# A change to a kernel

A Trainium2 kernel in raw Bass. Each change is traced through the code before it is run; then its result is given, and at the end why.

## The inputs

From the reference program:

~~~python
kernel_name = 'mk_xattn_ffn_d4_seqx_r8_39cdc7'
~~~

The reference program's inputs, by name, type and shape:

~~~text
x: float32 [8, 256, 128]
ctx_2048: float32 [8, 256, 256]
mask_BxS2_if0: int32 [8, 256]
mask_BxS2_fk1: float32 [8, 256]
L0_xattn_Wq: float32 [128, 1024]
L0_xattn_Wkv: float32 [256, 2048]
L0_xattn_null_kv: float32 [2, 64]
L0_xattn_Wout: float32 [1024, 128]
L0_xattn_ln_scale: float32 [128]
L0_xattn_ln_bias: float32 [128]
L0_ffn_W_r: float32 [128, 128]
L0_ffn_W_k: float32 [128, 128]
L0_ffn_W_v: float32 [128, 128]
L0_ffn_mu_r: float32 [128]
L0_ffn_mu_k: float32 [128]
L1_xattn_W_in: float32 [128, 128]
L1_xattn_b_in: float32 [128]
L1_xattn_g_res: float32 [128]
L1_xattn_g_init: float32 [256]
L1_ffn_weight: float32 [128, 128]
L1_ffn_aux_weight1: float32 [128, 128]
L1_ffn_aux_weight2: float32 [128, 128]
L1_ffn_bias: float32 [128]
L2_xattn_w_qkv: float32 [384, 128]
L2_xattn_w_proj: float32 [128, 128]
L2_xattn_b_proj: float32 [128]
L2_ffn_router_w: float32 [8, 128]
L2_ffn_w1_w: float32 [8, 512, 128]
L2_ffn_w1_b: float32 [8, 512]
L2_ffn_w2_w: float32 [8, 128, 512]
L2_ffn_w2_b: float32 [8, 128]
L2_ffn_wg_w: float32 [8, 512, 128]
L2_ffn_wg_b: float32 [8, 512]
L3_xattn_W_src: float32 [256, 256]
L3_xattn_b_src: float32 [256]
L3_xattn_W_tgt: float32 [128, 128]
L3_xattn_b_tgt: float32 [128]
L3_xattn_W_out: float32 [128, 256]
L3_xattn_b_out: float32 [128]
L3_ffn_router_w: float32 [128, 8]
L3_ffn_router_b: float32 [8]
L3_ffn_sw1: float32 [128, 256]
L3_ffn_sb1: float32 [256]
L3_ffn_sw2: float32 [256, 128]
L3_ffn_sb2: float32 [128]
L3_ffn_rw1: float32 [8, 128, 256]
L3_ffn_rb1: float32 [8, 256]
L3_ffn_rw2: float32 [8, 256, 128]
L3_ffn_rb2: float32 [8, 128]
~~~

## The kernel

This version passes the check below. Parts that the changes do not touch are left out, as marked.

~~~python
from contextlib import ExitStack
import numpy as np
import concourse.bass as bass
from concourse import mybir
F32 = mybir.dt.float32
F32R = mybir.dt.float32r
BF16 = mybir.dt.bfloat16
I32 = mybir.dt.int32
ALU = mybir.AluOpType
ACT = mybir.ActivationFunctionType
AX = mybir.AxisListType
P = 128
B, T, D = 8, 256, 128
CTX = 256
PAIRS = B // 2
TT = T // P
NT = 2 * TT
N = 2 * T
EPS = 1e-5
EPS_OUT = 1e-6
GH = 4
RING = 3
H0, D0 = 16, 64
H2, D2 = 16, 8
H3, D3 = 8, 16
NE = 8
F2 = 512
FT2 = F2 // P
F3 = 256
FT3 = F3 // P
E3 = NE + 1
NEG = -1.0e30
SLOT2, SLOT3 = 32, 64
MASKROW = 48
MROW = P - 1
class Attn:
    def __init__(self, name, groups_of_batch, halves, scale, srow):
        self.name, self.gpb, self.halves, self.scale, self.srow = name, groups_of_batch, halves, scale, srow
        self.groups = 2 * groups_of_batch
        self.items = GH * halves
        self.keys = 2 * P * halves
A0 = Attn("L0", H0 // GH, 1, float(D0) ** -0.5, D0)
A2 = Attn("L2", H2 // GH, 2, float(D2) ** -0.5, MROW)
A3 = Attn("L3", H3 // GH, 1, float(D3) ** -0.5, MROW)
def order(a):
    for q in range(2):
        yield "project", 0, q
        yield "take", 0, q
    for q in range(2):
        yield "split", 0, q
    yield "before", 0, 0
    yield from (("scores", 0, c) for c in range(GH))
    yield "project", 1, 0
    yield "take", 1, 0
    yield "turn", 0, 0
    yield "project", 1, 1
    yield "take", 1, 1
    for q in range(2):
        yield "split", 1, q
    late = []
    for u in range(a.groups):
        near, far = u + 1 < a.groups, u + 2 < a.groups
        for k in range(4):
            if near and k < 2:
                yield "scores", u + 1, 2 * k
            if far and k == 3:
                yield "project", u + 2, 1
            if near and k == 2:
                yield "turn", u + 1, 0
            for n in range(k * a.items // 4, (k + 1) * a.items // 4):
                yield "exp", u, n
                if n == k * a.items // 4:
                    if near and k < 2:
                        yield "scores", u + 1, 2 * k + 1
                    if far and k == 2:
                        yield "take", u + 2, 0
                if late and (late[0][0] != "values" or n % GH == 1):
                    yield late.pop(0)
                    if late and late[0][0] == "tail" and late[0][2] == 0:
                        yield late.pop(0)
                if n % GH == GH - 1:
                    late.append(("values", u, n // GH))
                    if n == a.items - 1 and u % a.gpb == a.gpb - 1:
                        late += [("tail", u // a.gpb, phase) for phase in range(3)]
            if far and k == 1:
                yield "project", u + 2, 0
            if far and k == 2:
                yield "split", u + 2, 0
            if far and k == 3:
                yield "take", u + 2, 1
                yield "split", u + 2, 1
    yield from late
EARLY = [("wq0", H0 * D0), ("ident", P), ("wk0", 2 * H0 * D0), ("wv0", 2 * H0 * D0),
         ("tri", 2 * T), ("decay", 2 * T), ("iota", T), ("srow", 2), ("nkcol", 1), ("esum", 4 * 32),
         ("nullv", H0 // 2 * P), ("wout0", H0 // 2 * D), ("sel0", H0 // 2 * P), ("wcT", D),
         ("a1", D), ("a2", D)]
LATE = [("wr", D), ("wk", D), ("wv", D), ("mu", 2), ("win", D), ("gres", 1),
        ("wq2", 4 * P), ("wk2", 4 * P), ("perm2", 4 * P), ("wv2", D), ("wp2", 2 * D), ("rt2", NE),
        ("bg2", NE * FT2), ("b12", NE * FT2), ("gb", 9), ("b2e", D), ("etri", NE * NE),
        ("wq3", 4 * P), ("wk3", 2 * 4 * P), ("bq3", 4), ("bk3", 4), ("msel", 4), ("wv3", 2 * D),
        ("wox3", D), ("wo3", 2 * D), ("rt3", NE), ("fw1", E3 * F3), ("fb1", E3 * FT3),
        ("fw2", E3 * FT3 * D), ("fb2", D)]
ROWS = [("nk", D0), ("ls0", D), ("lb0", D), ("ginit", D), ("bin", D), ("bff1", D), ("bp2", D),
        ("bv3", D), ("bo3", D), ("rb3", NE), ("sb2", D)]
SCRATCH = ("tri", "nullv", "wcT", "a1", "a2")
def signals():
    s = {}
    s.update(w_early=0, w_late=0, rows=0, pl=0, pre_dve=0, pre_pe=0, pre_act=0, pre_pool=0)
# ... lines 109 to 112 left out
    s.update(p_ss=1, p_rp=1, p_hp=1, p_eq=1, p_bd=1, p_bds=1, p_pb=1, p_g=1, p_dep=1, p_deps=1,
             p_pd=1, p_pds=1)
    for a in (A0, A2, A3):
        g, n = a.groups, a.name
        s.update({f"{n}proj": 2 * g, f"{n}score": 8 * g, f"{n}max": 8 * g, f"{n}mt": g, f"{n}mte": g,
                  f"{n}mrow": 16 * g, f"{n}st": a.items * g, f"{n}p": a.items * g,
                  f"{n}pv": a.halves * g})
    s.update(L0act=2 * 2 * A0.groups, L0qkr=2 * A0.groups, L0v=8, L0ve=8, L0o=A0.groups, L0oe=A0.groups,
             L0nul=2, L0pn=2, L0rr=2, L0r=8, L0rm=8, L0y=2, L0ys=2, L0yr=2, L0yx=2, L0init=1, xlb=1)
    s.update(f_a=1, f_r=1, f_k=1, f_rp=1, f_kp=1, f_th=1, f_kr=1, f_ka=1, f_v=1)
# ... lines 123 to 125 left out
    s.update(L3tm=2 * A3.groups, L3bp=2 * A3.groups,
             L3k=2 * A3.groups, L3q=GH * A3.groups, L3v=1, L3vt=1, L3ve=1, L3mask=1, L3xb=1)
    for n in ("L2", "L3"):
        s.update({f"{n}oe": 2, f"{n}tn": 2, f"{n}on": 2, f"{n}tb": 2, f"{n}ont": 2, f"{n}y": 2,
                  f"{n}yx": 2})
# ... lines 131 to 135 left out
    s.update(w_in0=64, w_in1=64, sb2x=1)
    return s
def program(nc, t, steps):
    sig = signals()
    sig.update(dve=steps[0], pool=steps[1])
    made = {}
    with ExitStack() as ctx:
        def sb(name, shape, dt=F32, where=None):
            return (where or ctx).enter_context(nc.sbuf_tensor(name + "_sb", shape, dt))
        S = {n: ctx.enter_context(nc.semaphore(n + "_sem")) for n in sig}
# ... lines 146 to 193 left out
        def region():
            return ExitStack()
# ... lines 196 to 227 left out
        bank = [ctx.enter_context(nc.psum_tensor(f"bank{i}", [P, 512], F32)) for i in range(8)]
        SB_, TB, OB, PJ, PX = bank[0:2], bank[2:4], bank[4:6], bank[6], bank[7]
        def turn(eng, it):
            base = {}
            for k in sorted({sig[n] for n in sig if sig[n]}):
                base[k] = eng.alloc_register(f"base{k}")
                eng.reg_alu(base[k], it, k, ALU.mult)
            return base, eng.alloc_register("count")
        def count(eng, regs, name, n=None, cut=False):
            base, value = regs
            n = sig[name] if n is None else n
            assert 0 < n <= sig[name], (name, n)
            eng.reg_add(value, base[sig[name]], n)
            if cut:
                eng.wait_ge(S[name], 1)
            return value
        def four(ap):
            return ap.rearrange("p (n d) -> p n d", n=NT)
        block = ctx.enter_context(nc.Block())
        def stack_row(a, u):
            if a is A0:
                return qk0[D0:D0 + 1, u % RING, :, 0, 0:T], mT[:, :]
            q = q2 if a is A2 else q3
            return q[MROW:MROW + 1, u % RING, :, :].bitcast(F32), mTr[:, :].bitcast(F32)
        @block.sync
        def _(sp):
            def load_pair(i, first):
                sp.dma_start(xin[:, :, :], t["x"][i].rearrange("p (n d) -> p n d", n=NT)).then_inc(S["x_in"], 16)
                sp.dma_start(ctxT[:, :, :, :], t["ctxT"][i].rearrange("p (k b j) -> p k b j", k=2, b=2)).then_inc(S["ctx_in"], 16)
                sp.dma_start(ctxN[:, :, :], t["ctxN"][i].rearrange("p (n d) -> p n d", n=NT)).then_inc(S["ctx_in"], 16)
                sp.dma_start(maskB[:, :], t["maskrow"][i].broadcast_to([P, N])).then_inc(S["ctx_in"], 16)
                sp.dma_start(maskC[:, :], t["maskcol"][i]).then_inc(S["ctx_in"], 16)
# ... lines 260 to 269 left out
                def at_cut(name, n=None):
                    return count(sp, regs, name, n, cut=True)
                def rows_of_maxima(a):
                    for u in range(a.groups):
                        sp.wait_ge(S[a.name + "mte"], at_cut(a.name + "mte", u + 1))
                        dst, src = stack_row(a, u)
                        sp.dma_start(dst, src).then_inc(S[a.name + "mrow"], 16)
                def expert(e):
                    if e >= 2:
                        sp.wait_ge(S["g_y"], at_cut("g_y", FT2 * (e - 1)))
                    sp.dma_start(stream[:, e % 2, :, :], t["experts"][e].rearrange("p (k f) -> p k f", k=3))\
                      .then_inc(S[f"w_in{e % 2}"], 16)
# ... lines 282 to 298 left out
        def _(pe):
# ... lines 300 to 315 left out
            with pe.Fori(0, PAIRS) as it:
                regs = turn(pe, it)
                def at(name, n=None):
                    return count(pe, regs, name, n)
                def norm_transposes(part):
                    for n in range(NT):
                        pe.wait_ge(S["xn"], at("xn", NT * part + n + 1))
                        m = pe.transpose(PX[:, n * P:(n + 1) * P], xn[:, n, :], ident[:, :])
                    m.then_inc(S["tr"], 1)
# ... lines 325 to 341 left out
                def depool_2():
                    pe.wait_ge(S["p_bds"], at("p_bds"))
                    for b in range(2):
                        for q in range(TT):
                            m = mm(SB_[1][:, b * T:(b + 1) * T], bds[:, b * TT + q, :], trib[:, q, :],
                                   start=(b == q == 0), stop=(q == 1), skip_group_check=True)
                    m.then_inc(S["p_pb"], 1)
                def depool_3():
                    pe.wait_ge(S["p_g"], at("p_g"))
                    pe.wait_ge(S["p_deps"], at("p_deps"))
                    for b in range(2):
                        for q in range(TT):
                            for s in range(TT):
                                m = mm(TB[1][:, (b * TT + q) * P:(b * TT + q + 1) * P],
                                       gsel[:, s, b, q * P:(q + 1) * P], dep[:, b * TT + s, :],
                                       start=(b == q == s == 0), stop=(s == 1), skip_group_check=True)
                    m.then_inc(S["p_pd"], 1)
                def project0(u, q):
                    b, pair = u // A0.gpb, 2 * (u % A0.gpb) + q
                    cols = slice(pair * P, (pair + 1) * P)
                    n = 2 * u + q
                    if n:
                        pe.wait_ge(S["L0act"], at("L0act", 2 * n))
                        pe.wait_ge(S["L0qkr"], at("L0qkr", n))
                    mm(PJ[:, 0:T], w["wq0"][:, cols], xnT[:, b * T:(b + 1) * T], start=True, stop=True)
                    for k in range(2):
                        m = mm(PJ[:, T:2 * T], w["wk0"][:, k * H0 * D0:][:, cols], ctxT[:, k, b, :],
                               start=(k == 0), stop=(k == 1), skip_group_check=True)
                    m.then_inc(S["L0proj"], 1)
                def project2(u, q):
                    b, s = u // A2.gpb, u % A2.gpb
                    if 2 * u + q:
                        pe.wait_ge(S["L2k"], at("L2k", u)) if q == 0 else pe.wait_ge(S["L2q"], at("L2q", GH * (u + 1)))
                    sl = slice(s * P, (s + 1) * P)
                    if q == 0:
                        m = mm(PJ[:, 0:T], w["wq2"][:, sl], xnT[:, b * T:(b + 1) * T], start=True, stop=True)
                    else:
                        mm(PJ[:, 0:T], w["perm2"][:, sl], ctxT[:, 0, b, :], start=True, stop=True)
                        m = mm(PJ[:, T:2 * T], w["wk2"][:, sl], xnT[:, b * T:(b + 1) * T],
                               start=True, stop=True, skip_group_check=True)
                    m.then_inc(S["L2proj"], 1)
                def project3(u, q):
                    b, s = u // A3.gpb, 2 * (u % A3.gpb) + q
                    n = 2 * u + q
                    if n:
                        pe.wait_ge(S["L3tm"], at("L3tm", n))
                    mm(PJ[:, 0:T], w["wq3"][:, s * P:(s + 1) * P], xnT[:, b * T:(b + 1) * T], start=True, stop=True)
                    for k in range(2):
                        m = mm(PJ[:, T:2 * T], w["wk3"][:, (k * 4 + s) * P:(k * 4 + s + 1) * P], ctxT[:, k, b, :],
                               start=(k == 0), stop=(k == 1), skip_group_check=True)
                    m.then_inc(S["L3proj"], 1)
                def scores(a, u, c):
                    for i in range(TT):
                        n = 8 * u + TT * c + i
                        if n >= 2:
                            pe.wait_ge(S[a.name + "max"], at(a.name + "max", n - 1))
                        dst = SB_[n % 2]
                        if a is A0:
                            if i == 0 and c % 2 == 0:
                                pe.wait_ge(S["L0qkr"], at("L0qkr", 2 * u + c // 2 + 1))
                            rows = slice(D0 * (c % 2), D0 * (c % 2 + 1))
                            m = mm(dst[:, 0:T + 2], qkr0[rows, u % 2, c // 2, 0, i * P:(i + 1) * P],
                                   qkr0[rows, u % 2, c // 2, 1, :],
                                   start=True, stop=True)
                        elif a is A2:
                            if i == 0 and c == 0:
                                pe.wait_ge(S["L2q"], at("L2q", GH * (u + 1)))
                                pe.wait_ge(S["L2k"], at("L2k", u + 1))
                            m = mm(dst[:, :], q2[0:MROW, u % RING, c, i * P:(i + 1) * P], k2[0:MROW, u % RING, :],
                                   start=True, stop=True)
                        else:
                            if i == 0 and c % 2 == 0:
                                pe.wait_ge(S["L3q"], at("L3q", 2 * (2 * u + c // 2 + 1)))
                                pe.wait_ge(S["L3k"], at("L3k", 2 * u + c // 2 + 1))
                            m = mm(dst[:, 0:T], q3[0:MROW, u % RING, c, i * P:(i + 1) * P],
                                   k3[0:MROW, u % RING, c // 2, :], start=True, stop=True)
                        m.then_inc(S[a.name + "score"], 1)
                def turn_maxima(a, u):
                    pe.wait_ge(S[a.name + "max"], at(a.name + "max", 8 * (u + 1)))
                    if u:
                        pe.wait_ge(S[a.name + "mte"], at(a.name + "mte", u))
                    if a is A0 and u == a.gpb + 1:
                        pe.wait_ge(S["L0yx"], at("L0yx", 1))
                    for i in range(TT):
                        src = nmS[:, u // a.gpb, i, u % a.gpb:P:32] if a is A0 else nm[:, u % 2, i, :]
                        m = pe.transpose(PX[0:GH, i * P:(i + 1) * P], src, ident[:, :])
                    m.then_inc(S[a.name + "mt"], 1)
                def scores_T(a, u, h, c):
                    n = a.items * u + GH * h + c
                    if n >= 2:
                        pe.wait_ge(S[a.name + "p"], at(a.name + "p", n - 1))
                    if h == c == 0:
                        pe.wait_ge(S[a.name + "mrow"], at(a.name + "mrow", 16 * (u + 1)))
                    dst = TB[n % 2]
                    for j in range(2):
                        key = slice((2 * h + j) * P, (2 * h + j + 1) * P)
                        if a is A0:
                            k, q = qk0[0:D0 + 1, u % RING, c, 1, key], qk0[0:D0 + 1, u % RING, c, 0, 0:T]
                        elif a is A2:
                            k, q = k2[:, u % RING, key], q2[:, u % RING, c, :]
                        else:
                            k, q = k3[:, u % RING, c // 2, key], q3[:, u % RING, c, :]
                        m = mm(dst[:, j * T:(j + 1) * T], k, q, start=(j == 0), stop=(j == 1), skip_group_check=True)
                    m.then_inc(S[a.name + "st"], 1)
                def values(a, u, h):
                    pe.wait_ge(S[a.name + "p"], at(a.name + "p", a.items * u + GH * (h + 1)))
                    b, g = u // a.gpb, u % a.gpb
                    buf = (a.halves * u + h) % 2
                    if a is A0:
                        if u:
                            pe.wait_ge(S["L0oe"], at("L0oe", u))
# ... lines 453 to 460 left out
                        m.then_inc(S["L0o"], 1)
                        if b and g == 0:
                            pe.wait_ge(S["L0rm"], at("L0rm", 4))
                        for j in range(2):
                            for c in range(GH):
                                m = mm(OB[1][32 * c:32 * c + 32, 0:T], w["esum"][:, g * 32:(g + 1) * 32],
                                       pbuf[:, buf, c, j * T:(j + 1) * T],
                                       start=(g == j == 0), stop=(g == a.gpb - 1 and j == 1), skip_group_check=True)
                        m.then_inc(S["L0pv"], 1)
                        return
                    if b and g == h == 0:
                        pe.wait_ge(S[a.name + "oe"], at(a.name + "oe", 1))
                    vv = v2 if a is A2 else v3
                    of_set = H2 // (2 * GH) if a is A2 else 1
                    s, first = g // of_set, g % of_set == 0
                    for j in range(2):
                        for c in range(GH):
                            m = mm(OB[0][32 * c:32 * c + 32, s * T:(s + 1) * T], vv[:, b, 2 * h + j, GH * g + c, :],
                                   pbuf[:, buf, c, j * T:(j + 1) * T], start=(first and h == j == 0),
                                   stop=(g % of_set == of_set - 1 and h == a.halves - 1 and j == 1),
                                   skip_group_check=True)
                    m.then_inc(S[a.name + "pv"], 1)
                def finish0(b):
                    pe.wait_ge(S["L0mte"], at("L0mte", A0.gpb * (b + 1) if b else A0.gpb + 1))
                    mm(PX[:, 0:T], wn0[:, :], xnT[:, b * T:(b + 1) * T], start=True, stop=False, skip_group_check=True)
                    for i in range(TT):
                        m = mm(PX[:, i * P:(i + 1) * P], nmS[:, b, i, :], ident[:, :], start=False, stop=(i == 1),
                               skip_group_check=True)
                    m.then_inc(S["L0nul"], 1)
                    pe.wait_ge(S["L0rr"], at("L0rr", b + 1))
                    for q in range(4):
                        dst = PX if q % 2 == 0 else OB[1]
                        if q >= 2:
                            pe.wait_ge(S["L0rm"], at("L0rm", 4 * b + q - 1))
                        for k in range(2):
                            m = mm(dst[:, k * T:(k + 1) * T], w["sel0"][:, (2 * q + k) * P:(2 * q + k + 1) * P],
                                   rr[:, :], start=(k == 0), stop=(k == 1), skip_group_check=True)
                        m.then_inc(S["L0r"], 1)
                    pe.wait_ge(S["L0rm"], at("L0rm", 4 * b + 4))
                    for i in range(TT):
                        for q in range(H0 // 2):
                            mm(PX[:, i * P:(i + 1) * P], oT0[:, q, i * P:(i + 1) * P], w["wout0"][:, q * D:(q + 1) * D],
                               start=(i == q == 0), stop=False, skip_group_check=True)
                        m = mm(PX[:, i * P:(i + 1) * P], pn[:, i * P:(i + 1) * P], nvw[:, :], start=False, stop=True,
                               skip_group_check=True)
                    m.then_inc(S["L0y"], 1)
                def finish(a, b, phase):
                    n = a.name
                    if phase == 0:
                        pe.wait_ge(S[n + "oe"], at(n + "oe", b + 1))
                        if b:
# ... lines 512 to 516 left out
                        m.then_inc(S[n + "tn"], 1)
                    elif phase == 1:
                        pe.wait_ge(S[n + "on"], at(n + "on", b + 1))
                        for k in range(NT):
                            m = pe.transpose(OB[1][:, k * P:(k + 1) * P], on[:, k, :], ident[:, :])
                        m.then_inc(S[n + "tb"], 1)
                    else:
                        pe.wait_ge(S[n + "ont"], at(n + "ont", b + 1))
                        wo = w["wp2"] if a is A2 else w["wo3"]
                        for i in range(TT):
                            dst = OB[1][:, i * P:(i + 1) * P]
# ... lines 528 to 533 left out
                        m.then_inc(S[n + "y"], 1)
                def attention(a, project, before, tail):
                    for step, u, n in order(a):
                        if step == "project":
                            project(u, n)
                        elif step == "scores":
                            scores(a, u, n)
                        elif step == "before":
                            before()
                        elif step == "turn":
                            turn_maxima(a, u)
                        elif step == "exp":
                            scores_T(a, u, n // GH, n % GH)
                        elif step == "values":
                            values(a, u, n)
                        elif step == "tail":
                            tail(u, n)
                def values0():
                    n = 0
                    for b in range(2):
# ... lines 554 to 564 left out
                def values2():
                    for n in range(NT):
                        m = mm(TB[0][:, n * P:(n + 1) * P], xnT[:, n * P:(n + 1) * P], w["wv2"][:, :],
                               start=(n == 0), stop=True, skip_group_check=True)
                    m.then_inc(S["L2v"], 1)
                    pe.wait_ge(S["L2ve"], at("L2ve", 4))
                    pe.wait_ge(S["L2ext"], at("L2ext"))
                def values3():
                    for n in range(NT):
                        for k in range(2):
                            m = mm(TB[0][:, n * P:(n + 1) * P], ctxT[:, k, n // TT, (n % TT) * P:(n % TT + 1) * P],
                                   w["wv3"][:, k * D:(k + 1) * D], start=(n == k == 0), stop=(k == 1),
                                   skip_group_check=True)
                    m.then_inc(S["L3v"], 1)
                    pe.wait_ge(S["L3ve"], at("L3ve"))
                def tokens_by(lhs, wgt, dst, name):
                    for n in range(NT):
                        m = mm(dst[:, n * P:(n + 1) * P], lhs[:, n * P:(n + 1) * P], wgt, start=(n == 0), stop=True,
                               skip_group_check=True)
                    m.then_inc(S[name], 1)
                def route(part, n, rt_):
                    pe.wait_ge(S["xT"], at("xT", part + 1))
                    for k in range(NT):
                        m = mm(PJ[:, k * NE:(k + 1) * NE], xnT[:, k * P:(k + 1) * P], rt_[:, :], start=(k == 0),
                               stop=True, skip_group_check=True)
                    m.then_inc(S[n + "lg"], 1)
                def gate_bias(n, b2):
                    pe.wait_ge(S[n + "gate"], at(n + "gate"))
                    for k in range(NT):
                        m = pe.transpose(PX[0:NE, k * P:(k + 1) * P], gates[:, k, :], ident[:, :])
                    m.then_inc(S[n + "gt"], 1)
                    pe.wait_ge(S[n + "gts"], at(n + "gts"))
                    for k in range(NT):
                        m = mm(PJ[:, k * P:(k + 1) * P], gT[:, k * P:(k + 1) * P], b2, start=(k == 0), stop=True,
                               skip_group_check=True)
                    m.then_inc(S[n + "bias"], 1)
                depool_1()
                norm_transposes(0)
                depool_2()
                pe.wait_ge(S["xT"], at("xT", 1))
                pe.wait_ge(S["L0init"], at("L0init"))
                depool_3()
                pe.wait_ge(S["p_pds"], at("p_pds"))
                attention(A0, project0, values0, lambda b, phase: finish0(b) if phase == 0 else None)
                norm_transposes(1)
                pe.wait_ge(S["w_late"], 16 * len(LATE))
                pe.wait_ge(S["f_k"], at("f_k"))
                mm(TB[0][:, :], w["wk"][:, :], xk, start=True, stop=True).then_inc(S["f_kp"], 1)
                pe.wait_ge(S["f_r"], at("f_r"))
                tokens_by(xr, w["wr"][:, :], SB_[0], "f_rp")
                pe.wait_ge(S["f_ka"], at("f_ka"))
                tokens_by(ka, w["wv"][:, :], SB_[1], "f_v")
                norm_transposes(2)
                pe.wait_ge(S["xT"], at("xT", 3))
                pe.wait_ge(S["L1w"], at("L1w"))
                tokens_by(xnT, win[:, :], SB_[0], "L1y")
                norm_transposes(3)
                pe.wait_ge(S["xT"], at("xT", 4))
                tokens_by(xnT, wc[:, :], SB_[1], "L1fy")
                norm_transposes(4)
                pe.wait_ge(S["xT"], at("xT", 5))
                pe.wait_ge(S["L2init"], at("L2init"))
                attention(A2, project2, values2, lambda b, phase: finish(A2, b, phase))
                norm_transposes(5)
                route(5, "L2", w["rt2"])
                def expert_out2(n):
                    e, f = n // FT2, n % FT2
                    pe.wait_ge(S["g_h"], at("g_h", n + 1))
                    if f == 0 and e >= 2:
                        pe.wait_ge(S["g_ty"], at("g_ty", e - 1))
                    for k in range(NT):
                        m = mm(OB[e % 2][:, k * P:(k + 1) * P], hb[:, n % 3, k * P:(k + 1) * P],
                               stream[:, e % 2, 2, f * P:(f + 1) * P], start=(f == 0 and k == 0), stop=(f == FT2 - 1),
                               skip_group_check=True)
                    m.then_inc(S["g_y"], 1)
# ... lines 640 to 662 left out
                def expert_out3(n):
                    e, f = n // FT3, n % FT3
                    pe.wait_ge(S["h_h"], at("h_h", n + 1))
                    if f == 0 and e >= 2:
                        pe.wait_ge(S["h_ty"], at("h_ty", e - 1))
                    for k in range(NT):
                        m = mm(OB[e % 2][:, k * P:(k + 1) * P], hb[:, n % 3, k * P:(k + 1) * P],
                               w["fw2"][:, n * D:(n + 1) * D], start=(f == 0 and k == 0), stop=(f == FT3 - 1),
                               skip_group_check=True)
                    m.then_inc(S["h_y"], 1)
# ... lines 673 to 683 left out
        def _(act):
# ... lines 685 to 687 left out
            with act.Fori(0, PAIRS) as it:
                regs = turn(act, it)
                def at(name, n=None):
                    return count(act, regs, name, n)
                def norm_out(part):
                    act.wait_ge(S["tr"], at("tr", part + 1))
                    f(xnT[:, :], PX[:, :], ACT.Copy).then_inc(S["xT"], 1)
                def turned(a, u):
                    act.wait_ge(S[a.name + "mt"], at(a.name + "mt", u + 1))
                    if u:
                        act.wait_ge(S[a.name + "mrow"], at(a.name + "mrow", 16 * u))
                    f((mT if a is A0 else mTr)[:, :], PX[0:GH, 0:T], ACT.Copy).then_inc(S[a.name + "mte"], 1)
                def exps(a, u, n):
                    k = a.items * u + n
                    act.wait_ge(S[a.name + "st"], at(a.name + "st", k + 1))
                    j = a.halves * u + n // GH
                    if n % GH == 0 and j >= 2:
                        act.wait_ge(S[a.name + "pv"], at(a.name + "pv", j - 1))
                    f(pbuf[:, j % 2, n % GH, :], TB[k % 2][:, :], ACT.Exp, scale=a.scale).then_inc(S[a.name + "p"], 1)
                def take0(u, q):
                    n = 2 * u + q
                    act.wait_ge(S["L0proj"], at("L0proj", n + 1))
                    if u >= RING:
                        act.wait_ge(S["L0st"], at("L0st", A0.items * (u - RING + 1)))
                    for c in range(2):
                        f(qk0[0:D0, u % RING, 2 * q + c, :, 0:T],
                          PJ[64 * c:64 * c + 64, :].rearrange("p (k t) -> p k t", k=2), ACT.Copy)\
                            .then_inc(S["L0act"], 1)
                def take2(u, q):
                    gb = w["gb"]
                    n = 2 * u + q
                    act.wait_ge(S["L2proj"], at("L2proj", n + 1))
                    if n >= 2:
                        act.wait_ge(S["L2q"], at("L2q", GH * u)) if q == 0 else act.wait_ge(S["L2k"], at("L2k", u))
                    if q == 0:
                        f(bpart[0][:, 0:T], PJ[:, 0:T], ACT.Copy, scale=gb[:, 0:1]).then_inc(S["L2bp"], 1)
                    else:
                        f(bpart[1][:, :], PJ[:, :], ACT.Identity, scale=gb[:, 2:3], bias=gb[:, 8:9])\
                            .then_inc(S["L2bp"], 1)
                def take3(u, q):
                    gb = w["gb"]
                    n = 2 * u + q
                    masked = (tmp, tmp2)[n % 2]
                    act.wait_ge(S["L3tm"], at("L3tm", n + 1))
                    if n >= 2:
                        act.wait_ge(S["L3k"], at("L3k", n - 1))
                    f(bpart[n % 2][:, 0:T], masked[:, 0:T], ACT.Copy, scale=gb[:, 4:5])
                    f(bpart[n % 2][:, T:2 * T], masked[:, T:2 * T], ACT.Copy, scale=gb[:, 6:7])\
                        .then_inc(S["L3bp"], 1)
                def attention(a, take, before, tail):
                    for step, u, n in order(a):
                        if step == "take":
                            take(u, n)
                        elif step == "before":
                            before()
                        elif step == "turn":
                            turned(a, u)
                        elif step == "exp":
                            exps(a, u, n)
                        elif step == "tail":
                            tail(u, n)
                def v0_out():
                    for n in range(0, 8, 2):
                        act.wait_ge(S["L0v"], at("L0v", n + 1))
                        b, j, h = n // 4, n // 2 % 2, n % 2
                        if n:
                            act.wait_ge(S["L0ve"], at("L0ve", n))
                        f(v0[:, b, j, h * 512:(h + 1) * 512], TB[n % 2][:, :], ACT.Copy).then_inc(S["L0ve"], 1)
                def v2_out():
                    act.wait_ge(S["L2v"], at("L2v"))
                    for b in range(2):
                        for k in range(2):
                            dst = v2[:, b, 2:4, :, 9 * k:9 * k + D2].rearrange("p j (s k c) d -> p j s k c d", s=2, k=2)[:, :, :, k]
                            src = TB[0][:, b * T:(b + 1) * T].rearrange("p (j s k c d) -> p j s k c d", j=2, s=2, k=2, c=4)[:, :, :, k]
                            f(dst.rearrange("p j s c d -> p (j s) c d"), src.rearrange("p j s c d -> p (j s) c d"),
                              ACT.Copy).then_inc(S["L2ve"], 1)
                def tail0(b, phase):
                    if phase:
                        return
                    act.wait_ge(S["L0nul"], at("L0nul", b + 1))
                    if b:
                        act.wait_ge(S["L0y"], at("L0y", b))
                    f(pn[:, :], PX[:, 0:T], ACT.Exp, scale=A0.scale).then_inc(S["L0pn"], 1)
                def tail(a):
                    n = a.name
                    def run(b, phase):
                        if phase == 0:
                            act.wait_ge(S[n + "pv"], at(n + "pv", a.halves * a.gpb * (b + 1)))
                            f(oe, OB[0][:, :], ACT.Copy).then_inc(S[n + "oe"], 1)
                        if phase == 1:
                            act.wait_ge(S[n + "tb"], at(n + "tb", b + 1))
                            f(ont, four(OB[1][:, :]), ACT.Copy).then_inc(S[n + "ont"], 1)
                    return run
                act.wait_ge(S["ctx_in"], at("ctx_in"))
                for n, unused in enumerate((xnT[:, 0:CTX], xnT[:, CTX:2 * CTX], pn[:, :], rr[:, :])):
# ... lines 783 to 787 left out
                f(dep, four(TB[0][:, :]), ACT.Copy).then_inc(S["p_deps"], 1)
                attention(A0, take0, v0_out, tail0)
                norm_out(1)
                act.wait_ge(S["f_kp"], at("f_kp"))
# ... lines 792 to 798 left out
                norm_out(4)
                attention(A2, take2, v2_out, tail(A2))
                norm_out(5)
                def route(n):
                    act.wait_ge(S[n + "dl"], at(n + "dl"))
                    f(ex[:, :, :], lg[:, :, :], ACT.Exp).then_inc(S[n + "ex"], 1)
                def gates_out(n):
                    act.wait_ge(S[n + "gt"], at(n + "gt"))
                    f(gT[:, :], PX[0:NE, :], ACT.Copy).then_inc(S[n + "gts"], 1)
                route("L2")
                for n in range(NE * FT2):
                    act.wait_ge(S["g_zg"], at("g_zg", n + 1))
# ... lines 811 to 827 left out
        def _(dve):
# ... lines 829 to 859 left out
            with dve.Fori(0, PAIRS) as it:
                regs = turn(dve, it)
                def at_cut(name, n=None):
                    return count(dve, regs, name, n, cut=True)
                def at(name, n=None):
                    return count(dve, regs, name, n)
                def mark(ins):
                    made["dve"] += 1
                    ins.then_inc(S["dve"], 1)
                    return made["dve"]
                def after(k):
                    dve.wait_ge(S["dve"], at_cut("dve", k))
                def link(ins):
                    after(mark(ins))
                def norm(part, src):
                    for n in range(NT):
                        k = mark(v.bn_stats(st6[:, n, :], src[:, n, :]))
                    after(k)
                    for n in range(NT):
                        m = v.bn_aggr(mv[:, n, :], st6[:, n, :])
                    m.then_inc(S["mv"], 1)
                    dve.wait_ge(S["rs"], at("rs", part + 1))
                    for n in range(NT):
                        v.tensor_scalar(xn[:, n, :], src[:, n, :], mv[:, n, 0:1], rs[:, n:n + 1], ALU.subtract,
                                        ALU.mult).then_inc(S["xn"], 1)
                    dve.wait_ge(S["xn"], at_cut("xn", NT * (part + 1)))
# ... lines 886 to 899 left out
                def round0(u, q):
                    n = 2 * u + q
                    dve.wait_ge(S["L0act"], at("L0act", 2 * (n + 1)))
                    if n == 0:
                        dve.wait_ge(S["L0init"], at("L0init"))
                    if u >= 2:
                        dve.wait_ge(S["L0score"], at("L0score", 8 * (u - 1)))
                    v.tensor_copy(qkr0[:, u % 2, q, :, 0:T], PJ[:, :].rearrange("p (k t) -> p k t", k=2))\
                        .then_inc(S["L0qkr"], 1)
                def q_low(q_, c, rows, x_, scale, high, signal):
                    v.scalar_tensor_tensor(q_[rows, c, :], x_[rows, 0:T], scale[rows, :], high[rows, 0:T].bitcast(F32),
                                           ALU.mult, ALU.add).then_inc(S[signal], 1)
                def split2(u, q):
                    gb = w["gb"]
                    dve.wait_ge(S["L2bp"], at("L2bp", 2 * u + q + 1))
                    if u >= RING:
                        dve.wait_ge(S["L2st"], at("L2st", A2.items * (u - RING + 1)))
                    if q == 0:
                        for c in range(GH):
                            q_low(q2[:, u % RING], c, slice(SLOT2 * c, SLOT2 * (c + 1)), PJ, gb[:, 1:2], bpart[0], "L2q")
                    else:
                        v.scalar_tensor_tensor(k2[:, u % RING, :], PJ[:, :], gb[:, 3:4], bpart[1][:, :].bitcast(F32),
                                               ALU.mult, ALU.add).then_inc(S["L2k"], 1)
                def mask3(u, q):
                    b, n = u // A3.gpb, 2 * u + q
                    s = 2 * (u % A3.gpb) + q
                    masked = (tmp, tmp2)[n % 2]
                    dve.wait_ge(S["L3proj"], at("L3proj", n + 1))
                    if n >= 2:
                        dve.wait_ge(S["L3q"], at("L3q", 2 * n - 2))
                    v.scalar_tensor_tensor(masked[:, 0:T], PJ[:, 0:T], w["bq3"][:, s:s + 1], mqk[:, b, 0, :], ALU.add,
                                           ALU.mult)
                    v.scalar_tensor_tensor(masked[:, T:2 * T], PJ[:, T:2 * T], w["bk3"][:, s:s + 1], mqk[:, b, 1, :],
                                           ALU.add, ALU.mult).then_inc(S["L3tm"], 1)
                def split3(u, q):
# ... lines 935 to 938 left out
                    if u >= RING:
                        dve.wait_ge(S["L3st"], at("L3st", A3.items * (u - RING + 1)))
                    v.scalar_tensor_tensor(k3[:, u % RING, q, :], masked[:, T:2 * T], gb[:, 7:8],
                                           bpart[n % 2][:, T:2 * T].bitcast(F32), ALU.mult, ALU.add)\
                        .then_inc(S["L3k"], 1)
                    for c in range(2):
                        q_low(q3[:, u % RING], 2 * q + c, slice(SLOT3 * c, SLOT3 * (c + 1)), masked, gb[:, 5:6],
                              bpart[n % 2], "L3q")
                def attention(a, take, split, before, out, tail):
                    for step, u, n in order(a):
                        if step == "take":
                            take(u, n)
                        elif step == "split":
                            split(u, n)
                        elif step == "scores":
                            maxima(a, u, n)
                        elif step == "before":
                            before()
                        elif step == "values":
                            out(u)
                        elif step == "tail":
                            tail(u, n)
                def v0_out():
                    for n in range(1, 8, 2):
                        dve.wait_ge(S["L0v"], at("L0v", n + 1))
                        dve.wait_ge(S["L0ve"], at("L0ve", n))
                        b, j, h = n // 4, n // 2 % 2, n % 2
                        v.tensor_copy(v0[:, b, j, h * 512:(h + 1) * 512], TB[n % 2][:, :]).then_inc(S["L0ve"], 1)
                def out0(u):
                    dve.wait_ge(S["L0o"], at("L0o", u + 1))
                    if u == A0.gpb:
                        dve.wait_ge(S["L0y"], at("L0y", 1))
                    g = u % A0.gpb
                    v.tensor_copy(oT0[:, 2 * g:2 * g + 2, :], OB[0][:, :].rearrange("p (k t) -> p k t", k=2))\
                        .then_inc(S["L0oe"], 1)
                def tail0(b, phase):
                    if phase:
                        return
                    dve.wait_ge(S["L0pn"], at("L0pn", b + 1))
                    dve.wait_ge(S["L0pv"], at("L0pv", A0.gpb * (b + 1)))
                    if b:
                        dve.wait_ge(S["L0r"], at("L0r", 4 * b))
                    link(v.tensor_tensor(rr[:, :], OB[1][:, 0:T], pn[:, :], ALU.add))
                    link(v.reciprocal(rr[:, :], rr[:, :]))
                    v.tensor_tensor(pn[:, :], pn[:, :], rr[:, :], ALU.mult).then_inc(S["L0rr"], 1)
                    dve.wait_ge(S["L0oe"], at("L0oe", A0.gpb * (b + 1)))
                    for q in range(4):
                        dve.wait_ge(S["L0r"], at("L0r", 4 * b + q + 1))
                        src = PX if q % 2 == 0 else OB[1]
                        o = oT0[:, 2 * q:2 * q + 2, :]
                        v.tensor_tensor(o, src[:, :].rearrange("p (k t) -> p k t", k=2), o, ALU.mult)\
                            .then_inc(S["L0rm"], 1)
                    dve.wait_ge(S["L0y"], at("L0y", b + 1))
                    for i in range(TT):
                        k = mark(v.bn_stats(st6[:, i, :], PX[:, i * P:(i + 1) * P]))
                    after(k)
                    for i in range(TT):
                        m = v.bn_aggr(mv[:, i, :], st6[:, i, :])
                    m.then_inc(S["L0ys"], 1)
                    dve.wait_ge(S["L0yr"], at("L0yr", b + 1))
                    for i in range(TT):
                        xt = x[:, b * TT + i, :]
                        link(v.tensor_scalar(xt, PX[:, i * P:(i + 1) * P], mv[:, i, 0:1], rs[:, i:i + 1], ALU.subtract,
                                             ALU.mult))
                        link(v.tensor_tensor(xt, xt, r["ls0"][:, :], ALU.mult))
                        m = v.tensor_tensor(xt, xt, xb[:, b * TT + i, :], ALU.add)
                    m.then_inc(S["L0yx"], 1)
                def tail(a):
                    n = a.name
                    def output(b):
                        dve.wait_ge(S[n + "y"], at(n + "y", b + 1))
                        if b == 0:
                            dve.wait_ge(S[n + "xb"], at(n + "xb"))
                        xs = x[:, b * TT:(b + 1) * TT, :]
                        m = v.tensor_tensor(xs, OB[1][:, 0:T].rearrange("p (i d) -> p i d", i=TT),
                                            xb[:, b * TT:(b + 1) * TT, :], ALU.add)
                        m.then_inc(S[n + "yx"], 1)
                    def run(b, phase):
                        if phase == 1:
                            return
                        if phase == 2:
                            output(b)
                            return
# ... lines 1022 to 1035 left out
                def v3_out():
                    dve.wait_ge(S["L3v"], at("L3v"))
                    v.tensor_tensor(gl[:, 0, :].rearrange("p (n d) -> p n d", n=NT), four(TB[0][:, :]),
                                    r["bv3"][:, None, :].broadcast_to([P, NT, D]), ALU.add).then_inc(S["L3vt"], 1)
                    dve.wait_ge(S["ctx_in"], at("ctx_in"))
                    dve.wait_ge(S["L2init"], at("L2init"))
                    dve.wait_ge(S["L3vt"], at_cut("L3vt"))
                    for n in range(NT):
                        m = v.tensor_scalar(v3[:, n // TT, n % TT, :, 0:D3],
                                            gl[:, 0, n * D:(n + 1) * D].rearrange("p (h d) -> p h d", h=H3),
                                            maskC[:, n:n + 1], None, ALU.mult)
                    m.then_inc(S["L3ve"], 1)
# ... lines 1048 to 1125 left out
                def weigh(n, e, bank_, sem_y, y_n, sem_ty, sem_acc, gated=True):
                    dve.wait_ge(S[sem_y], at(sem_y, y_n))
                    if e >= 2:
                        dve.wait_ge(S[sem_acc], at(sem_acc, e - 1))
                    dst = (tmp, tmp2)[e % 2]
                    if gated:
                        m = v.tensor_tensor(four(dst[:, :]), four(bank_[:, :]),
                                            gates[:, :, e:e + 1].broadcast_to([P, NT, D]), ALU.mult)
                    else:
                        m = v.tensor_copy(dst[:, :], bank_[:, :])
                    m.then_inc(S[sem_ty], 1)
# ... lines 1137 to 1167 left out
        def _(pool):
            g = nc.gpsimd
            made["pool"] = 0
            def bcast(row):
                return row[:, None, :].broadcast_to([P, NT, D])
            def pads0(behind):
                g.memset(qk0[0:D0, :, :, 0, T:T + 2], 0.0)
                for k in range(RING):
                    g.tensor_copy(qk0[0:D0, k, :, 1, T:T + 2], w["nkcol"][0:D0, :, None].broadcast_to([D0, GH, 2]))
                for k in range(2):
                    m = g.tensor_copy(qkr0[:, k, :, 1, T:T + 2], w["nkcol"][:, :, None].broadcast_to([P, 2, 2]))
                behind(m)
                g.memset(qk0[D0:D0 + 1, :, :, 1, :], 1.0).then_inc(S["L0init"], 1)
# ... lines 1181 to 1183 left out
            def first(ins):
                ins.then_inc(S["pre_pool"], 1)
                pool.wait_ge(S["pre_pool"], 1)
# ... lines 1187 to 1190 left out
            with pool.Fori(0, PAIRS) as it:
                regs = turn(pool, it)
                def at(name, n=None):
                    return count(pool, regs, name, n, cut=True)
                def link(ins):
                    made["pool"] += 1
                    ins.then_inc(S["pool"], 1)
                    pool.wait_ge(S["pool"], at("pool", made["pool"]))
                def inv_std(src, dst, scale, eps, signal, k=1):
                    n = dst.shape[1]
                    link(g.tensor_scalar(rt[:, 0:n], src, scale, eps, ALU.mult, ALU.add))
                    g.tensor_tensor(dst, rt[:, 0:n], half[:, 0:n], ALU.pow).then_inc(S[signal], 1)
                    pool.wait_ge(S[signal], at(signal, k))
                def norm(part, scale=1.0, eps=EPS):
                    pool.wait_ge(S["mv"], at("mv", part + 1))
                    inv_std(mv[:, :, 1], rs[:, :], scale, eps, "rs", part + 1)
                def tail0(b):
                    pool.wait_ge(S["L0ys"], at("L0ys", b + 1))
                    inv_std(mv[:, 0:TT, 1], rs[:, 0:TT], 1.0, EPS_OUT, "L0yr", b + 1)
# ... lines 1210 to 1304 left out
    step = 1e-3
# ... lines 1306 to 1353 left out
        at = 32 * cc + 9 * (u % 2)
# ... lines 1355 to 1392 left out
        at = 32 * (h % GH)
# ... lines 1394 to 1419 left out
STEPS = (83, 20)
def kernel(**inputs):
    import concourse.bacc as bacc
    from concourse.bass_utils import run_bass_kernel_spmd
    nc = bacc.Bacc("TRN2", target_bir_lowering=False, num_devices=1)
    arrays, t = {}, {}
    for name, a in layouts(inputs).items():
        arrays["in_" + name] = a
        t[name] = nc.dram_tensor("in_" + name, a.shape, mybir.dt.from_np(a.dtype), kind="ExternalInput").ap()
    t["out"] = nc.dram_tensor("out_0", (PAIRS, P, NT * D), F32, kind="ExternalOutput").ap()
    program(nc, t, STEPS)
    got = run_bass_kernel_spmd(nc, [arrays], core_ids=[0]).results[0]["out_0"]
    return got.reshape(PAIRS, P, 2, TT, D).transpose(0, 2, 3, 1, 4).reshape(B, T, D)
~~~

## The check

Each version is built for the chip and then run in the instruction-level simulator with its race detector on. The run must end, and the outputs must be finite and agree with the reference within bounds. A version can fail by a data race, a semaphore race, a deadlock, NaN or inf, wrong values, a read of memory that it has not written, or a refusal by the build. The simulator fills memory that was never written with NaN and refuses most reads of bytes that still belong to an earlier tile.

## Change 1, to the kernel above

~~~diff
--- before.py
+++ after.py
@@ -60,36 +60,33 @@
     late = []
     for u in range(a.groups):
         near, far = u + 1 < a.groups, u + 2 < a.groups
-        for k in range(4):
-            if near and k < 2:
-                yield "scores", u + 1, 2 * k
-            if far and k == 3:
-                yield "project", u + 2, 1
-            if near and k == 2:
-                yield "turn", u + 1, 0
-            for n in range(k * a.items // 4, (k + 1) * a.items // 4):
+        for step in STEPS_OF[a.name].split():
+            kind, n = step[:-1], int(step[-1])
+            if kind == "exp":
                 yield "exp", u, n
-                if n == k * a.items // 4:
-                    if near and k < 2:
-                        yield "scores", u + 1, 2 * k + 1
-                    if far and k == 2:
-                        yield "take", u + 2, 0
-                if late and (late[0][0] != "values" or n % GH == 1):
-                    yield late.pop(0)
-                    if late and late[0][0] == "tail" and late[0][2] == 0:
-                        yield late.pop(0)
                 if n % GH == GH - 1:
                     late.append(("values", u, n // GH))
                     if n == a.items - 1 and u % a.gpb == a.gpb - 1:
                         late += [("tail", u // a.gpb, phase) for phase in range(3)]
-            if far and k == 1:
-                yield "project", u + 2, 0
-            if far and k == 2:
-                yield "split", u + 2, 0
-            if far and k == 3:
-                yield "take", u + 2, 1
-                yield "split", u + 2, 1
+            elif kind == "values":
+                if late and late[0][0] == "values":
+                    yield late.pop(0)
+            elif kind == "tail":
+                if late and late[0][0] == "tail":
+                    yield late.pop(0)
+            elif kind in ("scores", "turn"):
+                if near:
+                    yield kind, u + 1, n
+            elif far:
+                yield kind, u + 2, n
     yield from late
+STEPS_OF = {
+    "L0": "scores0 exp0 scores1 exp1 scores2 scores3 project0 take0 exp2 project1 take1 turn0 exp3 values0 tail0",
+    "L2": "scores0 exp0 scores1 project0 take0 exp1 values0 tail0 split0 exp2 scores2 exp3 tail0 scores3 project1 take1 "
+          "exp4 exp5 values0 tail0 turn0 exp6 split1 exp7",
+    "L3": "scores0 exp0 scores1 project0 take0 scores2 exp1 scores3 tail0 split0 project1 take1 turn0 exp2 tail0 exp3 "
+          "values0 tail0 split1",
+}
 EARLY = [("wq0", H0 * D0), ("ident", P), ("wk0", 2 * H0 * D0), ("wv0", 2 * H0 * D0),
          ("tri", 2 * T), ("decay", 2 * T), ("iota", T), ("srow", 2), ("nkcol", 1), ("esum", 4 * 32),
          ("nullv", H0 // 2 * P), ("wout0", H0 // 2 * D), ("sel0", H0 // 2 * P), ("wcT", D),
~~~

### Trace

1. Hunk, one line each.
   - The `for k in range(4)` body of `order` is replaced by a walk over `STEPS_OF[a.name].split()`. This alters only the order of "scores", "project", "take", "split", "turn", "exp", "values" and "tail" on PE, ACT and DVE.
   - "values" now pops `late` only if its head is a "values". "tail" pops one entry only if the head is a "tail". The old double pop for tail phase 0 is gone.
   - `STEPS_OF` is a new module constant with one string per layer. No shape, buffer, bank or semaphore is added. What the order touches includes `pbuf`, `TB`, `SB_`, `PJ`, `PX`, `OB`, and the counts `L0p`, `L0pv`, `L0st`, `L0score`, `L0max`, `L0proj`, `L0act`, `L0qkr`, `L0mte`, with the counts that L2 and L3 have in their place.

2. Parsing. `kind, n = step[:-1], int(step[-1])` gives ("scores", 0), ("exp", 3) and so on, and every index is one digit. `STEPS_OF` is defined after `order`, but it is looked up when the generator runs, after the module has loaded. This closes.

3. Does the L0 string still issue every projection? It has project0, take0, project1 and take1, each yielding group u+2 while `far`. With `A0.groups` = 8, u = 0..5 yields groups 2..7. The prologue covers groups 0 and 1, so coverage is whole.
   The L0 string has no "split". Whether DVE runs `round0` as its take or as its split in L0 is decided in a left-out call. If it were the split, `L0qkr` would stop at 4 and PE would wait for ever. That line is not printed, so nothing rests on it.

4. First trip, u = 0. PE issues scores(1,0), scores_T(0,0), scores(1,1), scores_T(0,1), scores(1,2), scores(1,3), project(2,0), scores_T(0,2), project(2,1), turn(1), scores_T(0,3), values(0).
   `project0(2,1)` has n = 5 and waits `L0act` ≥ 10 and `L0qkr` ≥ 5. ACT reaches take(2,0) before its exp(0,2), and it needs only `L0proj` ≥ 5, posted by project(2,0). If DVE's take is `round0`, its wait `L0score` ≥ 8 is met by group 0.
   `turn_maxima(1)` waits `L0max` ≥ 16, and all eight matmuls of group 1 are issued before it. No cycle appears here.

5. `late` in L0, by hand. At u = 0, 1 and 2, exp3 appends ("values", u, 0), "values0" pops it, and "tail0" finds nothing.
   At u = 3, `u % a.gpb == a.gpb - 1` holds with gpb = 4. exp3 therefore appends values(3) and tails (0, phase 0), (0, phase 1), (0, phase 2). "values0" pops values(3) and "tail0" pops phase 0 alone. Phases 1 and 2 stay queued.
   Both phases are empty for L0 (`finish0(b) if phase == 0 else None`, and `if phase: return` in the ACT and DVE tails), yet both occupy the head of the list.

6. Does finish0(0) itself hang at u = 3? It waits `L0mte` ≥ `A0.gpb + 1` = 5. turn(4) is issued earlier in the same trip and ACT copies it at its own turn0, so this is met.
   It then waits `L0rr`, which DVE posts after `L0pn` (ACT's tail, after exp(3,3)) and `L0pv` ≥ 4 (values 0..3, all issued). At u = 4, turn(5) waits `L0yx` ≥ 1. That comes from DVE's tail after `L0y`, which finish0(0) posts. The path is acyclic.

7. Middle trips.
   - u = 4: after exp3, `late` is [phase 1, phase 2, values(4)]. "values0" sees a tail and pops nothing. "tail0" pops phase 1.
   - u = 5: after exp3, `late` is [phase 2, values(4), values(5)]. "values0" pops nothing. "tail0" pops phase 2.
   - u = 6: before exp3, `late` is [values(4), values(5)]. The first "values0" of this trip comes after exp3, and only there is values(4) popped.

   So when u = 6 begins, PE has issued values(0) to values(3), four `L0pv` increments.

8. Can ACT tolerate that lag? `exps` has `j = a.halves * u + n // GH`. For u = 5, j = 5 and the wait is `L0pv` ≥ 4, which values(0..3) meet.
   For u = 6, n = 0, j = 6 and ACT waits on `at(a.name + "pv", j - 1)`, which is `L0pv` ≥ 5. The fifth increment comes from values(4), through `m.then_inc(S["L0pv"], 1)`.

9. Can PE reach values(4) without ACT? PE must first pass the four `scores_T` of u = 6. Their n is 24, 25, 26 and 27, with the wait `at(a.name + "p", n - 1)` once n ≥ 2.
   - n = 24 needs `L0p` ≥ 23, and n = 25 needs 24. Both are met by groups 0..5, which give 24.
   - n = 26 needs `L0p` ≥ 25. The 25th increment is exp(6,0), the one standing at `L0pv` ≥ 5.

   PE therefore stops at `scores_T(6, 0, 2)` before values(4), while ACT stops at exp(6,0) until values(4). These waits stand on each engine's own instruction stream, and neither can be passed over.

10. Could another increment release either wait? `signals` sets `{n}pv` to `a.halves * g` = 8 for L0 per trip of the pair loop, one per values call. `{n}p` is 32, one per `exps` call. In the first trip of the loop both bases are 0, so nothing left from an earlier pair can supply the count. The cycle is closed.

11. Remaining places, briefly. L2 has eight items and "tail0" three times per group, so its tail phases drain faster. L3 has "tail0" three times as well. Both come after the L0 attention on PE, so they are not reached. No new access pattern, operand or engine appears, so no rule of the build is touched. In L0 the guards on `TB`, `pbuf` and `SB_` are counted waits that travel inside the functions, so the reorder removes none of them up to the stop.

12. Weighing. The finding in steps 7 to 9 holds on every schedule and in the first pair. The empty tail phases block "values0" at u = 4 and u = 5, values falls two groups behind, and the two-slot `pbuf` guard needs it sooner. The possible lack of a split for `round0` would end in the same kind of stop, only earlier. The forecast is a hang: PE waits for `L0p` 25 and ACT for `L0pv` 5.

Verdict before the run: it deadlocks (chance of passing: 3 in 100).

### Result

The version deadlocked.

~~~text
DeadlockException: Deadlock detected!
simulate(): machine quiescent with 15 timeline(s) still parked — deadlock:
  Core 0: PE waits for ACT, ACT waits for PE.
  The program has branches, so an instruction said to be still to come may never run.
  Core 0: PE is stuck at I-1022 (Matmult, kernel.py:441): L0p_sem (Sem138) is 24 and must be >= 25. ACT I-3125 (Activation, kernel.py:703) adds 1 on each pass of its loop, and ACT is stuck in that loop at I-3308; 31 more instructions would add to it.
  Core 0: ACT is stuck at I-3308 (Activation, kernel.py:703): L0pv_sem (Sem139) is 4 and must be >= 5. PE I-550 (Matmult, kernel.py:463) adds 1 on each pass of its loop, and PE is stuck in that loop at I-1022; 7 more instructions would add to it.
  Core 0: DVE is stuck at I-4569 (RegisterAlu, just before kernel.py:969): L0o_sem (Sem162) is 4 and must be >= 5. PE I-542 (Matmult, kernel.py:454) adds 1 on each pass of its loop, and PE is stuck in that loop at I-1022; 7 more instructions would add to it.
  Core 0: PL is stuck at I-5840 (TensorScalarPtr, kernel.py:1198): L0ys_sem (Sem170) is 1 and must be >= 2. DVE I-4454 (BNStatsAggregate, kernel.py:993
~~~

## Trying a fix

Steps 5, 7 to 9 found this: the empty phases block "values0", so `L0pv` stays at 4 against ACT's 5 and `L0p` at 24 against PE's 25. The cure is draining all three phases within u = 3, so the L0 string needs two further "tail0" steps.

~~~diff
--- before.py
+++ after.py
@@ -82,5 +82,5 @@
     yield from late
 STEPS_OF = {
-    "L0": "scores0 exp0 scores1 exp1 scores2 scores3 project0 take0 exp2 project1 take1 turn0 exp3 values0 tail0",
+    "L0": "scores0 exp0 scores1 exp1 scores2 scores3 project0 take0 exp2 project1 take1 turn0 exp3 values0 tail0 tail0 tail0",
     "L2": "scores0 exp0 scores1 project0 take0 exp1 values0 tail0 split0 exp2 scores2 exp3 tail0 scores3 project1 take1 "
           "exp4 exp5 values0 tail0 turn0 exp6 split1 exp7",
~~~

At u = 3 all phases leave `late`, so each L0 group pops its own values. L2 skips one values at u = 4, but values(4,0) then precedes `scores_T` k = 42, and exp(5,0) gets `L2pv` 9; no cycle closes. L3 drains in time. The main risk is L3's "split1" behind the first tail phase, if left-out lines let the tail's buffers share `tmp2` or `bpart`. The recounted waits outweigh it. Chance of passing: 76 in 100.

The patched version passed the check.

The pass confirms that the L0 cycle is gone and that L2 and L3 end in order; the patched version was not run on a chip. The patch cures the fault, adds no wait and gives up none of the change. The cause's "needs two further "tail0" steps" is too strong: by the count of `late`, one more would pop values(4) at u = 5. The L2 string still skips one values at u = 4, harmlessly. The risk in `tmp2` or `bpart` was a guess at left-out lines.

## Why change 1 failed

The deciding rule comes from the code: `exps` waits for `L0pv` ≥ `j - 1`, so the values of a group may lag only as far as the two slots of `pbuf` allow, and an empty tail entry in `late` delays them as a full one would.

The earlier kernel was protected by popping one `late` entry at each exp when the head was not a "values" or when `n % GH == 1`, plus a double pop for phase 0. All three phases were gone by the end of u = 4.

A chip would stop too: the waits are in each engine's stream, and the Trainium skill on debugging hangs names an unsatisfiable set of semaphore waits as a cause of hangs (not run).

The trace in hindsight. The forecast was right, and steps 7 to 9 decided it. Step 1 says too much: the hunk alters more than the order, because the L0 string drops the "split" steps of groups 2 to 7, as step 3 itself notes. Step 3 left open whether DVE's L0 take is `round0`, since that call is left out. The result settles it: PE got as far as group 6, and `project0` waits `L0qkr` ≥ n, so `L0qkr` did not stop at 4. The earlier hang that step 12 kept as possible did not occur. L2 and L3, passed over in step 11, were not reached in the failing run; the patched version ran through both.

To carry over. When a software-pipelined order is rewritten around one mixed first-in-first-out list, count the entries pushed and popped per group, empty ones included. Then compare the delay of the blocked kind with the depth of the buffer that its semaphore guards.
